# Gram stage of the DLRM tower: one 32-column matmul per sample placed by PSUM quadrant, with a tighter gram layout and the matching unit moves

A Trainium2 kernel in raw Bass, reviewed for correctness before it was run.

## The reference

~~~python
import numpy as np
import jax
import jax.numpy as jnp
def _softmax(x, axis=-1):
    return jax.nn.softmax(x, axis=axis)
def _gelu(x):
    return jax.nn.gelu(x, approximate=True)
def _silu(x):
    return jax.nn.silu(x)
def _sigmoid(x):
    return jax.nn.sigmoid(x)
def _layernorm(x, axis=-1, eps=1e-05):
    m = jnp.mean(x, axis=axis, keepdims=True)
    v = jnp.var(x, axis=axis, keepdims=True)
    return (x - m) / jnp.sqrt(v + eps)
def _scatter_add(tgt, idx, src, axis=0):
    return tgt.at[idx].add(src)
def _segment_sum(src, seg, n):
    return jax.ops.segment_sum(src, seg, n)
kernel_name = 'mk_dlrm_tower_d1_rec_r8_986b79'
def setup_inputs(seed: int=0):
    np.random.seed(seed)
    _w = jnp.asarray
    def _rec_inputs():
        import jax
        import jax.numpy as jnp
        _tk = jax.random.key(seed)
        ids = jnp.stack([jax.random.randint(jax.random.fold_in(_tk, 200 + f), (512,), 0, v, jnp.int32) for f, v in enumerate([1000, 12500, 1000, 1000, 125000, 1000, 12500, 1000, 12500, 12500, 1250, 1250, 1250, 1250, 12500, 1250, 1250, 1000, 12500, 1250, 1000, 1250, 12500, 1250, 1000, 1000])], axis=1)
        tbl_0 = 0.05 * jax.random.normal(jax.random.fold_in(_tk, 500 + 0), (1000, 128), jnp.float32)
        tbl_1 = 0.05 * jax.random.normal(jax.random.fold_in(_tk, 500 + 1), (12500, 128), jnp.float32)
        tbl_2 = 0.05 * jax.random.normal(jax.random.fold_in(_tk, 500 + 2), (1000, 128), jnp.float32)
        tbl_3 = 0.05 * jax.random.normal(jax.random.fold_in(_tk, 500 + 3), (1000, 128), jnp.float32)
        tbl_4 = 0.05 * jax.random.normal(jax.random.fold_in(_tk, 500 + 4), (125000, 128), jnp.float32)
        tbl_5 = 0.05 * jax.random.normal(jax.random.fold_in(_tk, 500 + 5), (1000, 128), jnp.float32)
        tbl_6 = 0.05 * jax.random.normal(jax.random.fold_in(_tk, 500 + 6), (12500, 128), jnp.float32)
        tbl_7 = 0.05 * jax.random.normal(jax.random.fold_in(_tk, 500 + 7), (1000, 128), jnp.float32)
        tbl_8 = 0.05 * jax.random.normal(jax.random.fold_in(_tk, 500 + 8), (12500, 128), jnp.float32)
        tbl_9 = 0.05 * jax.random.normal(jax.random.fold_in(_tk, 500 + 9), (12500, 128), jnp.float32)
        tbl_10 = 0.05 * jax.random.normal(jax.random.fold_in(_tk, 500 + 10), (1250, 128), jnp.float32)
        tbl_11 = 0.05 * jax.random.normal(jax.random.fold_in(_tk, 500 + 11), (1250, 128), jnp.float32)
        tbl_12 = 0.05 * jax.random.normal(jax.random.fold_in(_tk, 500 + 12), (1250, 128), jnp.float32)
        tbl_13 = 0.05 * jax.random.normal(jax.random.fold_in(_tk, 500 + 13), (1250, 128), jnp.float32)
        tbl_14 = 0.05 * jax.random.normal(jax.random.fold_in(_tk, 500 + 14), (12500, 128), jnp.float32)
        tbl_15 = 0.05 * jax.random.normal(jax.random.fold_in(_tk, 500 + 15), (1250, 128), jnp.float32)
        tbl_16 = 0.05 * jax.random.normal(jax.random.fold_in(_tk, 500 + 16), (1250, 128), jnp.float32)
        tbl_17 = 0.05 * jax.random.normal(jax.random.fold_in(_tk, 500 + 17), (1000, 128), jnp.float32)
        tbl_18 = 0.05 * jax.random.normal(jax.random.fold_in(_tk, 500 + 18), (12500, 128), jnp.float32)
        tbl_19 = 0.05 * jax.random.normal(jax.random.fold_in(_tk, 500 + 19), (1250, 128), jnp.float32)
        tbl_20 = 0.05 * jax.random.normal(jax.random.fold_in(_tk, 500 + 20), (1000, 128), jnp.float32)
        tbl_21 = 0.05 * jax.random.normal(jax.random.fold_in(_tk, 500 + 21), (1250, 128), jnp.float32)
        tbl_22 = 0.05 * jax.random.normal(jax.random.fold_in(_tk, 500 + 22), (12500, 128), jnp.float32)
        tbl_23 = 0.05 * jax.random.normal(jax.random.fold_in(_tk, 500 + 23), (1250, 128), jnp.float32)
        tbl_24 = 0.05 * jax.random.normal(jax.random.fold_in(_tk, 500 + 24), (1000, 128), jnp.float32)
        tbl_25 = 0.05 * jax.random.normal(jax.random.fold_in(_tk, 500 + 25), (1000, 128), jnp.float32)
        _rk = jax.random.fold_in(_tk, 7)
        r_dense_features = -0.000520686 + 1.00062 * jax.random.normal(jax.random.fold_in(_rk, 101), (512, 128), jnp.float32)
        W_top1 = 0.0405887 * jax.random.normal(jax.random.fold_in(_tk, 801), (607, 512), jnp.float32)
        W_top2 = 0.0441942 * jax.random.normal(jax.random.fold_in(_tk, 802), (512, 256), jnp.float32)
        W_top3 = 0.0625 * jax.random.normal(jax.random.fold_in(_tk, 803), (256, 1), jnp.float32)
        b_top1 = jnp.zeros((512,), jnp.float32)
        b_top2 = jnp.zeros((256,), jnp.float32)
        return (r_dense_features, ids, tbl_0, tbl_1, tbl_2, tbl_3, tbl_4, tbl_5, tbl_6, tbl_7, tbl_8, tbl_9, tbl_10, tbl_11, tbl_12, tbl_13, tbl_14, tbl_15, tbl_16, tbl_17, tbl_18, tbl_19, tbl_20, tbl_21, tbl_22, tbl_23, tbl_24, tbl_25, W_top1, b_top1, W_top2, b_top2, W_top3)
    r_dense_features, ids, tbl_0, tbl_1, tbl_2, tbl_3, tbl_4, tbl_5, tbl_6, tbl_7, tbl_8, tbl_9, tbl_10, tbl_11, tbl_12, tbl_13, tbl_14, tbl_15, tbl_16, tbl_17, tbl_18, tbl_19, tbl_20, tbl_21, tbl_22, tbl_23, tbl_24, tbl_25, W_top1, b_top1, W_top2, b_top2, W_top3 = _rec_inputs()
    def _L0_rec_setup():
        import jax, jax.numpy as jnp
        import numpy as np
        NUM_SPARSE = 26
        EMBED_DIM = 128
        BATCH = 2048
        key = jax.random.key(seed)
        k1, k2 = jax.random.split(key)
        dense_features = jax.random.normal(k1, (BATCH, EMBED_DIM), dtype=jnp.float32)
        sparse_features = jax.random.normal(k2, (BATCH, NUM_SPARSE, EMBED_DIM), dtype=jnp.float32)
        return {'dense_features': dense_features, 'sparse_features': sparse_features}
    _L0_rec_all = _L0_rec_setup()
    _L0_rec_in = {k: v for k, v in _L0_rec_all.items() if k in ()}
    del _L0_rec_all
    return {'r_dense_features': r_dense_features, 'ids': ids, 'tbl_0': tbl_0, 'tbl_1': tbl_1, 'tbl_2': tbl_2, 'tbl_3': tbl_3, 'tbl_4': tbl_4, 'tbl_5': tbl_5, 'tbl_6': tbl_6, 'tbl_7': tbl_7, 'tbl_8': tbl_8, 'tbl_9': tbl_9, 'tbl_10': tbl_10, 'tbl_11': tbl_11, 'tbl_12': tbl_12, 'tbl_13': tbl_13, 'tbl_14': tbl_14, 'tbl_15': tbl_15, 'tbl_16': tbl_16, 'tbl_17': tbl_17, 'tbl_18': tbl_18, 'tbl_19': tbl_19, 'tbl_20': tbl_20, 'tbl_21': tbl_21, 'tbl_22': tbl_22, 'tbl_23': tbl_23, 'tbl_24': tbl_24, 'tbl_25': tbl_25, 'W_top1': W_top1, 'b_top1': b_top1, 'W_top2': W_top2, 'b_top2': b_top2, 'W_top3': W_top3}
def reference(r_dense_features, ids, tbl_0, tbl_1, tbl_2, tbl_3, tbl_4, tbl_5, tbl_6, tbl_7, tbl_8, tbl_9, tbl_10, tbl_11, tbl_12, tbl_13, tbl_14, tbl_15, tbl_16, tbl_17, tbl_18, tbl_19, tbl_20, tbl_21, tbl_22, tbl_23, tbl_24, tbl_25, W_top1, b_top1, W_top2, b_top2, W_top3):
    import jax
    import jax.numpy as jnp
    def _L0_rec_ref(dense_features, sparse_features):
        import jax, jax.numpy as jnp
        import numpy as np
        NUM_SPARSE = 26
        EMBED_DIM = 128
        BATCH = 2048
        F = NUM_SPARSE + 1
        combined = jnp.concatenate([dense_features[:, None, :], sparse_features], axis=1)
        interactions = jnp.einsum('bfd,bgd->bfg', combined, combined)
        iu, ju = jnp.triu_indices(F, k=1)
        interactions_flat = interactions[:, iu, ju]
        return jnp.concatenate([dense_features, interactions_flat], axis=1)
    e = jnp.stack([tbl_0[ids[:, 0]], tbl_1[ids[:, 1]], tbl_2[ids[:, 2]], tbl_3[ids[:, 3]], tbl_4[ids[:, 4]], tbl_5[ids[:, 5]], tbl_6[ids[:, 6]], tbl_7[ids[:, 7]], tbl_8[ids[:, 8]], tbl_9[ids[:, 9]], tbl_10[ids[:, 10]], tbl_11[ids[:, 11]], tbl_12[ids[:, 12]], tbl_13[ids[:, 13]], tbl_14[ids[:, 14]], tbl_15[ids[:, 15]], tbl_16[ids[:, 16]], tbl_17[ids[:, 17]], tbl_18[ids[:, 18]], tbl_19[ids[:, 19]], tbl_20[ids[:, 20]], tbl_21[ids[:, 21]], tbl_22[ids[:, 22]], tbl_23[ids[:, 23]], tbl_24[ids[:, 24]], tbl_25[ids[:, 25]]], axis=1)
    z = _L0_rec_ref(r_dense_features, e)
    z = z.reshape(z.shape[0], -1)
    h = jnp.concatenate([z, r_dense_features], axis=1)
    h = jnp.maximum(h @ W_top1 + b_top1, 0.0)
    h = jnp.maximum(h @ W_top2 + b_top2, 0.0)
    y = h @ W_top3
    return y
_drawn_inputs = setup_inputs
def setup_inputs(seed=0):
    import zlib
    import numpy as np
    out = dict(_drawn_inputs(seed))
    spreads = {'b_top1': (0.0, 0.1), 'b_top2': (0.0, 0.1)}
    factors = {}
    for name, (base, spread) in spreads.items():
        noise = np.random.default_rng([zlib.crc32(name.encode()), seed]).standard_normal(out[name].shape)
        drawn = base * np.exp(spread * noise) if base else spread * noise
        out[name] = jnp.asarray(drawn.astype(out[name].dtype))
    for name, factor in factors.items():
        out[name] = (out[name] * factor).astype(out[name].dtype)
    return out
~~~

## The kernel before

This version passed the check below.

~~~python
from contextlib import ExitStack
import concourse.bass as bass
from concourse import mybir
F32 = mybir.dt.float32
BF16 = mybir.dt.bfloat16
F16 = mybir.dt.float16
I32 = mybir.dt.int32
U32 = mybir.dt.uint32
ALU = mybir.AluOpType
ACT = mybir.ActivationFunctionType
P = 128
Q = 32
QUADS = P // Q
SLOTS = 32
GROUP = 4
RESIDENT = 5
PARTS = 3
BANKS = 2
CHUNKS = 7
def dlrm_tower(nc, dense, ids, small_ids, small, tables, w1_dense, w1_pairs, w2, vectors, out):
    B, D = dense.shape
    F = len(small) + 1 + len(tables)
    TILES = B // P
    N1, N2 = w1_dense.shape[2], w2.shape[2]
    C1, C2 = N1 // P, N2 // P
    PITCH = P
    G = QUADS * CHUNKS
    GROUPS = [range(g, min(g + GROUP, F)) for g in range(RESIDENT, F, GROUP)]
    NG = len(GROUPS)
    UNITS = 4
    UQ = Q // UNITS
    LAST = TILES - 1
    V = small[0].shape[0]
    VP = next(p for p in range(P, 0, -1) if V % p == 0)
    VC = V // VP
    assert C1 == 4 and NG - 3 + 1 == C1 and C2 == 2 and D == P and F <= G and QUADS * G <= PITCH and NG == 6 and TILES * P == 512 and V <= 2048
    with ExitStack() as ctx:
        def sb(name, shape, dt=F32):
            return ctx.enter_context(nc.sbuf_tensor(name, shape, dt))
        def ps(name, shape):
            return ctx.enter_context(nc.psum_tensor(name, shape, F32))
        def sem(name):
            return ctx.enter_context(nc.semaphore(name))
        ids_sb = sb("ids_sb", [P, TILES, F - 1], I32)
        dense_sb = sb("dense_sb", [P, TILES, D])
        rows = sb("rows", [P, TILES, len(tables), D])
        cols = sb("cols", [P, TILES, P, SLOTS])
        pairs = sb("pairs", [P, 2, CHUNKS, P])
        identity = sb("identity", [P, P])
        table = sb("table", [VP, RESIDENT, VC, D])
        residue = sb("residue", [VP, VC, D])
        parts = sb("parts", [VP, 2, PARTS, VC, D], BF16)
        onehot = sb("onehot", [VP, 2, VC, TILES * P], BF16)
        ids_wide = sb("ids_wide", [P, 2, TILES * P], I32)
        ids16 = sb("ids16", [P, 2, TILES * P], F16)
        row_index = sb("row_index", [VP, VC], I32)
        row_number = sb("row_number", [VP, VC])
        w1d = sb("w1d", [P, 2, N1])
        w1ds = sb("w1ds", [P, N1])
        w1p = sb("w1p", [P, CHUNKS, N1])
        w2s = sb("w2s", [P, C1, N2])
        vec = sb("vec", [P, C1 + C2 + C2])
        h1 = sb("h1", [P, C1, P])
        h2 = sb("h2", [P, C2, P])
        y = sb("y", [1, B])
        b1, b2, w3 = vec[:, 0:C1], vec[:, C1:C1 + C2], vec[:, C1 + C2:C1 + 2 * C2]
        y_tiles = y[:, :].rearrange("o (q k t) -> o t k q", k=QUADS, t=TILES)
        turned = ps("turned", [P, BANKS, GROUP, P])
        gram = ps("gram", [P, 2 * UQ * PITCH])
        layer_ps = ps("layer_ps", [P, 2, 4 * P])
        found_ps = [gram[:, j * TILES * P:(j + 1) * TILES * P] for j in range(2)]
        h1_ps = [layer_ps[:, n // 2, n % 2 * P:(n % 2 + 1) * P] for n in range(C1)]
        h2_ps = [layer_ps[:, m, 2 * P:3 * P] for m in range(C2)]
        y_ps = layer_ps[0:1, 0, 3 * P:4 * P]
        ids_landed = sem("ids_landed")
        dense_landed = sem("dense_landed")
        table_landed = [sem(f"table_landed{j}") for j in range(RESIDENT)]
        row_index_ready = sem("row_index_ready")
        row_number_ready = sem("row_number_ready")
        wide_landed = [sem(f"wide_landed{j}") for j in range(RESIDENT)]
        ids16_ready = sem("ids16_ready")
        onehot_ready = sem("onehot_ready")
        high_ready = sem("high_ready")
        residue_ready = sem("residue_ready")
        middle_ready = sem("middle_ready")
        low_ready = sem("low_ready")
        found = sem("found")
        found_copied = sem("found_copied")
        gathered = [[sem(f"gathered{t}_{k}") for k in range(NG)] for t in range(TILES)]
        w1d_landed = sem("w1d_landed")
        w1p_landed = sem("w1p_landed")
        w2_landed = sem("w2_landed")
        vec_landed = sem("vec_landed")
        identity_zeroed = sem("identity_zeroed")
        identity_ready = sem("identity_ready")
        cols_zeroed = sem("cols_zeroed")
        w1d_summed = sem("w1d_summed")
        group_turned = [sem(f"group_turned{b}") for b in range(BANKS)]
        group_copied = [sem(f"group_copied{b}") for b in range(BANKS)]
        unit_done = sem("unit_done")
        unit_moved = [sem(f"unit_moved_{e}") for e in ("act", "dve")]
        h1_done = [sem(f"h1_done_{e}") for e in ("act", "dve")]
        h1_relued = [sem(f"h1_relued_{e}") for e in ("act", "dve")]
        h2_done = [sem(f"h2_done_{e}") for e in ("act", "dve")]
        h2_relued = [sem(f"h2_relued_{e}") for e in ("act", "dve")]
        y_done = sem("y_done")
        y_copied = sem("y_copied")
        y_stored = sem("y_stored")
        def bank(t, k):
            return (t * NG + k) % BANKS
        def uses(t, k, b):
            return (t * NG + k + BANKS - 1 - b) // BANKS
        def beside_lookup(j):
            k = 2 * (j - (RESIDENT - NG // 2))
            return range(k, k + 2) if k >= 0 else range(0)
        def beside_stage(k):
            return {NG - 2: range(0), NG - 1: range(0), NG: range(NG - 2, NG)}.get(k, range(k, k + 1))
        block = ctx.enter_context(nc.Block())
        @block.sync
        def _(sp):
            sp.dma_start(ids_sb[:], ids.rearrange("(p t) f -> p t f", t=TILES)).then_inc(ids_landed, 16)
            for j in range(RESIDENT):
                if j >= 2:
                    sp.wait_ge(ids16_ready, j - 1)
                sp.dma_start(ids_wide[:, j % 2], small_ids[j:j + 1, :].to_broadcast([P, TILES * P])).then_inc(wide_landed[j], 16)
                rows_of = small[j].rearrange("(p c) d -> p c d", c=VC)
                for p0, p1 in ((0, VP // 16 * 16), (VP // 16 * 16, VP)):
                    sp.dma_start(table[p0:p1, j], rows_of[p0:p1]).then_inc(table_landed[j], 16)
            sp.dma_start(dense_sb[:], dense.rearrange("(p t) d -> p t d", t=TILES)).then_inc(dense_landed, 16)
            sp.wait_ge(found, 1)
            sp.dma_start(w1d[:], w1_dense).then_inc(w1d_landed, 16)
            sp.dma_start(vec[:], vectors).then_inc(vec_landed, 16)
            sp.dma_start(w1p[:], w1_pairs).then_inc(w1p_landed, 16)
            sp.dma_start(w2s[:], w2).then_inc(w2_landed, 16)
            sp.wait_ge(y_copied, TILES)
            sp.dma_start(out.rearrange("b o -> o b"), y[:]).then_inc(y_stored, 16)
            sp.wait_ge(y_stored, 16)
        @block.gpsimd
        def _(pool):
            pool.memset(identity[:], 0.0).then_inc(identity_zeroed, 1)
            pool.wait_ge(identity_zeroed, 1)
            pool.affine_select(out=identity[:], in_=identity[:], compare_op=ALU.not_equal, fill=1.0, base=0,
                               pattern=[[-1, P]], channel_multiplier=1).then_inc(identity_ready, 1)
            pool.iota(row_index[:], pattern=[[1, VC]], base=0, channel_multiplier=VC).then_inc(row_index_ready, 1)
            pool.wait_ge(ids_landed, 16)
            for t in range(TILES):
                for k in range(NG):
                    for f in GROUPS[k]:
                        n = f - RESIDENT - 1
                        if n >= 0:
                            pool.indirect_dma_start(
                                rows[:, t, n, :], None, tables[n], bass.IndirectOffsetOnAxis(
                                    ap=ids_sb[:, t, f - 1:f].bitcast(U32), axis=0)
                            ).then_inc(gathered[t][k], 16)
        @block.tensor
        def _(pe):
            def transposes(t, k):
                b = bank(t, k)
                if t == 0 and k == 0:
                    pe.wait_ge(dense_landed, 16)
                pe.wait_ge(gathered[t][k], 16 * (len(GROUPS[k]) - (k == 0)))
                if uses(t, k, b) > 0:
                    pe.wait_ge(group_copied[b], uses(t, k, b))
                for n, f in enumerate(GROUPS[k]):
                    row = dense_sb[:, t, :] if f == RESIDENT else rows[:, t, f - RESIDENT - 1, :]
                    last = pe.transpose(turned[:, b, n, :], row, identity[:])
                last.then_inc(group_turned[b], 1)
            def look_up(j):
                if j >= 2:
                    pe.wait_ge(found_copied, j - 1)
                for part, ready in enumerate((high_ready, middle_ready, low_ready)):
                    pe.wait_ge(ready, j + 1)
                    for c in range(VC):
                        if part == 0:
                            pe.wait_ge(onehot_ready, VC * j + c + 1)
                        last = pe.matmul(found_ps[j % 2], parts[:, j % 2, part, c, :], onehot[:, j % 2, c, :],
                                         start=(part == 0 and c == 0), stop=(part == PARTS - 1 and c == VC - 1))
                last.then_inc(found, 1)
            def wait_for_cols(t, groups):
                for b in range(BANKS):
                    pe.wait_ge(group_copied[b], uses(t, groups, b))
            def gram_units(t, u0, u1):
                for u in range(u0, u1):
                    if UNITS * t + u >= 2:
                        for moved in unit_moved:
                            pe.wait_ge(moved, UNITS * t + u - 1)
                    for q in range(u * UQ, (u + 1) * UQ):
                        four = cols[:, t, QUADS * q:QUADS * (q + 1), :]
                        at = q % (2 * UQ) * PITCH
                        last = pe.matmul(gram[:, at:at + QUADS * G], four.rearrange("d k f -> d (k f)"),
                                         four[:, :, 0:G], start=True, stop=True)
                    last.then_inc(unit_done, 1)
            def layer1(n, weights, rhs, start=False, stop=False):
                return pe.matmul(h1_ps[n], weights[:, n * P:(n + 1) * P], rhs,
                                 start=start and n % 2 == 0, stop=stop, skip_group_check=True)
            def layer1_dense(t):
                pe.wait_ge(w1d_summed, 1)
                if t > 0:
                    pe.wait_ge(y_copied, t)
                for n in range(C1):
                    layer1(n, w1ds, cols[:, t, :, RESIDENT].rearrange("d (q k) -> d k q", k=QUADS), start=True)
            def layer1_pairs(t, n):
                pe.wait_ge(w1p_landed, 16)
                for c in range(CHUNKS):
                    last = layer1(n, w1p[:, c, :], pairs[:, t % 2, c, :], stop=(c == CHUNKS - 1))
                if n % 2 == 1:
                    last.then_inc(h1_done[n // 2], 1)
            def layer2(t):
                pe.wait_ge(w2_landed, 16)
                for m in range(C2):
                    for n in range(C1):
                        if m == 0 and n % 2 == 0:
                            pe.wait_ge(h1_relued[n // 2], t + 1)
                        last = pe.matmul(h2_ps[m], w2s[:, n, m * P:(m + 1) * P], h1[:, n, :],
                                         start=(n == 0), stop=(n == C1 - 1))
                    last.then_inc(h2_done[m], 1)
            def layer3(t):
                pe.wait_ge(vec_landed, 16)
                for m in range(C2):
                    pe.wait_ge(h2_relued[m], t + 1)
                    last = pe.matmul(y_ps, w3[:, m:m + 1], h2[:, m, :], start=(m == 0), stop=(m == C2 - 1))
                last.then_inc(y_done, 1)
            def stage(s, k):
                if k == 0:
                    if s == 0:
                        pe.wait_ge(cols_zeroed, 1)
                        pe.wait_ge(found_copied, RESIDENT)
                    if s > 0:
                        layer2(s - 1)
                    wait_for_cols(s, NG)
                    gram_units(s, 0, 1)
                    if s > 0:
                        layer3(s - 1)
                    gram_units(s, 1, 2)
                if k == 1:
                    gram_units(s, 2, 4)
                if k == 2:
                    layer1_dense(s)
                if k == 3:
                    for moved in unit_moved:
                        pe.wait_ge(moved, UNITS * (s + 1))
                if k >= 3:
                    layer1_pairs(s, k - 3)
            pe.wait_ge(identity_ready, 1)
            for j in range(RESIDENT):
                for k in beside_lookup(j):
                    transposes(0, k)
                look_up(j)
            for s in range(TILES):
                for k in range(NG + 1):
                    stage(s, k)
                    if s + 1 < TILES:
                        for g in beside_stage(k):
                            transposes(s + 1, g)
            layer2(TILES - 1)
            layer3(TILES - 1)
        def copy_group(eng, copy, t, k):
            b = bank(t, k)
            eng.wait_ge(group_turned[b], uses(t, k, b) + 1)
            f0, n = GROUPS[k][0], len(GROUPS[k])
            copy(cols[:, t, :, f0:f0 + n].rearrange("d b f -> d f b"),
                 turned[:, b, 0:n, :]).then_inc(group_copied[b], 1)
        def move_units(eng, copy, t, e, u0, u1):
            for u in range(u0, u1):
                eng.wait_ge(unit_done, UNITS * t + u + 1)
                unit = gram[:, u % 2 * UQ * PITCH:(u % 2 + 1) * UQ * PITCH].rearrange("f (q n) -> f q n", n=PITCH)
                for quad in (2 * e, 2 * e + 1):
                    for j in range(QUADS):
                        g = quad * G + CHUNKS * j
                        last = copy(pairs[Q * j:Q * (j + 1), t % 2, :, Q * quad + u * UQ:Q * quad + (u + 1) * UQ],
                                    unit[Q * quad:Q * (quad + 1), :, g:g + CHUNKS].rearrange("f q c -> f c q"))
                last.then_inc(unit_moved[e], 1)
        @block.scalar
        def _(act):
            def relu_h1(t):
                act.wait_ge(vec_landed, 16)
                act.wait_ge(h1_done[0], t + 1)
                for n in range(2):
                    last = act.activation(h1[:, n, :], h1_ps[n], ACT.Relu, bias=b1[:, n:n + 1])
                last.then_inc(h1_relued[0], 1)
            def relu_h2(t):
                act.wait_ge(h2_done[0], t + 1)
                act.activation(h2[:, 0, :], h2_ps[0], ACT.Relu, bias=b2[:, 0:1]).then_inc(h2_relued[0], 1)
            def convert_ids(j):
                act.wait_ge(wide_landed[j], 16)
                if j >= 2:
                    act.wait_ge(onehot_ready, VC * (j - 1))
                act.copy(ids16[:, j % 2, :], ids_wide[:, j % 2, :]).then_inc(ids16_ready, 1)
            def split_table(j):
                act.wait_ge(table_landed[j], 32)
                if j >= 2:
                    act.wait_ge(found, j - 1)
                act.copy(parts[:, j % 2, 0], table[:, j]).then_inc(high_ready, 1)
                act.wait_ge(residue_ready, j + 1)
                act.copy(parts[:, j % 2, 1], residue[:]).then_inc(middle_ready, 1)
            def copy_found(j):
                act.wait_ge(found, j + 1)
                act.copy(cols[:, :, :, j].rearrange("d t b -> d (t b)"), found_ps[j % 2]).then_inc(found_copied, 1)
            def stage(s, k):
                if k == 0:
                    if s > 0:
                        relu_h2(s - 1)
                    move_units(act, act.copy, s, 0, 0, 2)
                if k == 1:
                    move_units(act, act.copy, s, 0, 2, 4)
                if k == 4:
                    relu_h1(s)
            convert_ids(0)
            split_table(0)
            convert_ids(1)
            for j in range(RESIDENT):
                for k in beside_lookup(j):
                    if bank(0, k) == 0:
                        copy_group(act, act.copy, 0, k)
                if j + 1 < RESIDENT:
                    split_table(j + 1)
                copy_found(j)
                if j + 2 < RESIDENT:
                    convert_ids(j + 2)
            for s in range(TILES):
                for k in range(NG + 1):
                    stage(s, k)
                    for g in beside_stage(k):
                        if s + 1 < TILES and bank(s + 1, g) == 0:
                            copy_group(act, act.copy, s + 1, g)
            relu_h2(TILES - 1)
        @block.vector
        def _(dve):
            def relu_h1(t):
                dve.wait_ge(vec_landed, 16)
                dve.wait_ge(h1_done[1], t + 1)
                for n in range(2, C1):
                    last = dve.tensor_scalar(h1[:, n, :], h1_ps[n], b1[:, n:n + 1], 0.0, ALU.add, ALU.max)
                last.then_inc(h1_relued[1], 1)
            def relu_h2(t):
                dve.wait_ge(h2_done[1], t + 1)
                dve.tensor_scalar(h2[:, 1, :], h2_ps[1], b2[:, 1:2], 0.0, ALU.add, ALU.max).then_inc(h2_relued[1], 1)
            def copy_y(t):
                dve.wait_ge(y_done, t + 1)
                dve.tensor_copy(y_tiles[:, t, :, :],
                                y_ps.rearrange("o (k q) -> o k q", k=QUADS)).then_inc(y_copied, 1)
            def one_hot(j):
                dve.wait_ge(ids16_ready, j + 1)
                if j >= 2:
                    dve.wait_ge(found, j - 1)
                for c in range(VC):
                    dve.tensor_scalar(onehot[:, j % 2, c, :], ids16[0:VP, j % 2, :], row_number[:, c:c + 1],
                                      None, ALU.is_equal).then_inc(onehot_ready, 1)
            def prepare(j):
                if j == 0:
                    one_hot(j)
                else:
                    dve.wait_ge(low_ready, j)
                dve.wait_ge(high_ready, j + 1)
                dve.tensor_tensor(residue[:], table[:, j], parts[:, j % 2, 0], ALU.subtract).then_inc(residue_ready, 1)
                if j > 0:
                    one_hot(j)
                dve.wait_ge(middle_ready, j + 1)
                dve.tensor_tensor(parts[:, j % 2, 2], residue[:], parts[:, j % 2, 1],
                                  ALU.subtract).then_inc(low_ready, 1)
            def stage(s, k):
                if k == 0:
                    if s > 0:
                        relu_h2(s - 1)
                    move_units(dve, dve.tensor_copy, s, 1, 0, 1)
                    if s > 0:
                        copy_y(s - 1)
                    move_units(dve, dve.tensor_copy, s, 1, 1, 2)
                if k == 1:
                    move_units(dve, dve.tensor_copy, s, 1, 2, 4)
                if k == 6:
                    relu_h1(s)
            dve.memset(cols[:, 0, :, F:SLOTS], 0.0)
            dve.memset(cols[:, 1, :, F:SLOTS], 0.0)
            dve.wait_ge(row_index_ready, 1)
            dve.tensor_copy(row_number[:], row_index[:]).then_inc(row_number_ready, 1)
            dve.wait_ge(row_number_ready, 1)
            prepare(0)
            for j in range(RESIDENT):
                for k in beside_lookup(j):
                    if bank(0, k) == 1:
                        copy_group(dve, dve.tensor_copy, 0, k)
                if j + 1 < RESIDENT:
                    prepare(j + 1)
            for t in range(2, TILES):
                last = dve.memset(cols[:, t, :, F:SLOTS], 0.0)
            last.then_inc(cols_zeroed, 1)
            dve.wait_ge(w1d_landed, 16)
            dve.tensor_tensor(w1ds[:], w1d[:, 0, :], w1d[:, 1, :], ALU.add).then_inc(w1d_summed, 1)
            for s in range(TILES):
                for k in range(NG + 1):
                    stage(s, k)
                    for g in beside_stage(k):
                        if s + 1 < TILES and bank(s + 1, g) == 1:
                            copy_group(dve, dve.tensor_copy, s + 1, g)
            relu_h2(TILES - 1)
            copy_y(TILES - 1)
def kernel(**inputs):
    import numpy as np
    import concourse.bacc as bacc
    from concourse.bass_utils import run_bass_kernel_spmd
    a = {k: np.ascontiguousarray(v) for k, v in inputs.items()}
    dense, ids = a["r_dense_features"], a["ids"]
    tables = [a[f"tbl_{n}"] for n in range(ids.shape[1])]
    w1, w2, w3 = a["W_top1"], a["W_top2"], a["W_top3"]
    D, F, N1 = dense.shape[1], len(tables) + 1, w1.shape[1]
    small_rows = min(len(t) for t in tables)
    small = [n for n, t in enumerate(tables) if len(t) == small_rows][:RESIDENT]
    order = small + [n for n in range(len(tables)) if n not in small]
    slot = {n: s + (s >= len(small)) for s, n in enumerate(order)}
    slot_of = [len(small)] + [slot[n] for n in range(len(tables))]
    w1_dense = np.ascontiguousarray(np.stack([w1[:D], w1[-D:]], axis=1))
    w1_pairs = np.zeros((P, CHUNKS, N1), w1.dtype)
    row = D
    for f in range(F):
        for g in range(f + 1, F):
            first, second = sorted((slot_of[f], slot_of[g]))
            w1_pairs[SLOTS * (second // CHUNKS) + first, second % CHUNKS] = w1[row]
            row += 1
    arrays = {
        "dense": dense, "ids": ids[:, order],
        "small_ids": ids[:, small].reshape(P, -1, len(small)).transpose(2, 1, 0).reshape(len(small), -1),
        **{f"table{s}": tables[n] for s, n in enumerate(order)},
        "w1_dense": w1_dense, "w1_pairs": w1_pairs,
        "w2": np.ascontiguousarray(w2.reshape(N1 // P, P, -1).transpose(1, 0, 2)),
        "vectors": np.concatenate([v.reshape(-1, P).T for v in (a["b_top1"], a["b_top2"], w3)], axis=1),
    }
    nc = bacc.Bacc("TRN2", target_bir_lowering=False, num_devices=1)
    ap = {k: nc.dram_tensor(k, v.shape, mybir.dt.from_np(v.dtype), kind="ExternalInput").ap()
          for k, v in arrays.items()}
    out = nc.dram_tensor("out", (dense.shape[0], 1), F32, kind="ExternalOutput").ap()
    dlrm_tower(nc, ap["dense"], ap["ids"], ap["small_ids"], [ap[f"table{s}"] for s in range(len(small))],
               [ap[f"table{s}"] for s in range(len(small), len(order))],
               ap["w1_dense"], ap["w1_pairs"], ap["w2"], ap["vectors"], out)
    arrays = {k: np.ascontiguousarray(v) for k, v in arrays.items()}
    return run_bass_kernel_spmd(nc, [arrays], core_ids=[0]).results[0]["out"]
~~~

## The change

The pairwise-interaction stage used to multiply four samples together as a 128 by 112 product and keep only the four diagonal blocks. This version issues one 32 by 28 matmul per sample and places the four samples of a group in the four 32-partition column tiles of the array, so no off-diagonal product is computed and the small matmuls can overlap. Each group of four now needs only G = 28 PSUM columns, so the pitch of `gram` falls from 128 to 28, and `move_units` reads every quadrant at the same column offset.

~~~diff
--- before.py
+++ after.py
@@ -184,12 +184,12 @@
                     if UNITS * t + u >= 2:
                         for moved in unit_moved:
                             pe.wait_ge(moved, UNITS * t + u - 1)
                     for q in range(u * UQ, (u + 1) * UQ):
-                        four = cols[:, t, QUADS * q:QUADS * (q + 1), :]
-                        at = q % (2 * UQ) * PITCH
-                        last = pe.matmul(gram[:, at:at + QUADS * G], four.rearrange("d k f -> d (k f)"),
-                                         four[:, :, 0:G], start=True, stop=True)
+                        at = q % (2 * UQ) * G
+                        for k in range(QUADS):
+                            one = cols[:, t, QUADS * q + k, :]
+                            last = pe.matmul(gram[Q * k:Q * (k + 1), at:at + G], one, one[:, 0:G], start=True, stop=True)
                     last.then_inc(unit_done, 1)
             def layer1(n, weights, rhs, start=False, stop=False):
                 return pe.matmul(h1_ps[n], weights[:, n * P:(n + 1) * P], rhs,
                                  start=start and n % 2 == 0, stop=stop, skip_group_check=True)
@@ -262,12 +262,12 @@
                  turned[:, b, 0:n, :]).then_inc(group_copied[b], 1)
         def move_units(eng, copy, t, e, u0, u1):
             for u in range(u0, u1):
                 eng.wait_ge(unit_done, UNITS * t + u + 1)
-                unit = gram[:, u % 2 * UQ * PITCH:(u % 2 + 1) * UQ * PITCH].rearrange("f (q n) -> f q n", n=PITCH)
+                unit = gram[:, u % 2 * UQ * G:(u % 2 + 1) * UQ * G].rearrange("f (q n) -> f q n", n=G)
                 for quad in (2 * e, 2 * e + 1):
                     for j in range(QUADS):
-                        g = quad * G + CHUNKS * j
+                        g = CHUNKS * j
                         last = copy(pairs[Q * j:Q * (j + 1), t % 2, :, Q * quad + u * UQ:Q * quad + (u + 1) * UQ],
                                     unit[Q * quad:Q * (quad + 1), :, g:g + CHUNKS].rearrange("f q c -> f c q"))
                 last.then_inc(unit_moved[e], 1)
         @block.scalar
~~~

## The check

The check is the build for the chip, then a run in the instruction-level simulator with its race detector on. The run must end, and the outputs must be finite and agree with the reference within bounds. The ways it can end:

A. it passes
B. a data race: two accesses to the same memory (SBUF, PSUM or DRAM) that nothing orders, a PSUM bank conflict among them
C. a semaphore race: a wait that different increments can meet, or an increment or clear that is not ordered with a wait and can change what the wait sees
D. deadlock or hang: instructions wait on each other for ever, whether the build finds the cycle, the simulator stops, or the run times out
E. NaN or inf turns up in an output or on the way
F. wrong values: finite, but they differ from the reference by more than the check allows
G. a read of memory that was never written or still holds another tile's data, or an access out of bounds
H. the build refuses the kernel: no space, an operand or instruction that the hardware rules do not allow, or a check of the builder such as low-precision accumulation
I. the chip stops the program with an error

## The review, before the run

The change touches the PE writes to `gram`, the ACT and DVE reads of it in `move_units`, and nothing else.

**Bank placement of the two unit buffers (least trusted).**
- `gram` is `[P, 2 * UQ * PITCH]`, or 2048 fp32, which is four banks of 512.
- Before, `at = q % 16 * 128`. Even units filled columns 0–1023 (two banks) and odd units filled 1024–2047 (the other two).
- Now `at = q % (2 * UQ) * G`. Even units fill columns 0–223 and odd units fill 224–447.
- That is bytes 0–895 and 896–1791, so both halves of the double buffer sit in one 2 KiB bank.

The waits did not move. For U = `UNITS * t + u`, the guard is `if UNITS * t + u >= 2`, with a wait for `moved >= U - 1`. That proves unit U-2 has been moved, but says nothing of unit U-1.
- U = 1 has no wait at all. In stage (0, 0), PE finishes unit 0, fires `unit_done`, and goes straight on to unit 1.
- At `unit_done >= 1`, ACT starts reading partitions 0–63 and DVE partitions 64–127 of the same bank. Each engine has eight copies to do.
- Meanwhile PE issues 32 matmuls that write all four quadrants of that bank.
- U = 2 waits only for unit 0, so it can write while unit 1 is being read. The same holds for every later unit.

The bytes are disjoint, but the bank and the quadrants are not. The Trainium skill's PSUM page says a TensorE write and an ACT or DVE access to one bank × quadrant at the same time is a collision, even on disjoint columns.

The rest of the kernel keeps this discipline:
- `turned` has one bank per copier.
- `h1_done` fires once per bank pair.
- `h2_ps[m]` alternates banks.
- `layer1_dense` waits for `y_copied` before touching bank 0 of `layer_ps` again.

ACT and DVE reading one unit together are safe, because they take different quadrants. Only the PE against the readers is exposed.

**Operand legality.**
- Stationary `one` is [128, 32] and moving `one[:, 0:G]` is [128, 28].
- The output starts at partition 0, 32, 64 or 96, all legal column-tile starts on the skill's tensor engine page.
- No tile position is passed, so the builder must derive it from the output. No earlier matmul here writes at a nonzero start partition, and 96 with K = 128 in fp32 has no precedent in this file. Some risk of a refusal remains.
- Each output is 28 columns and stays inside one bank (maximum end 448).

**Values and indices.**
- `gram[32k+f, at+g]` is the dot product of slots f and g for sample 4q+k.
- `move_units` reads `Q * quad + f` at columns `CHUNKS * j + c` and writes pair row `Q * j + f` and column `Q * quad + q`. This matches the old diagonal block once `quad * G` is dropped. Safe.
- The rearrange with n = 28 splits 224 into 8 × 28. Safe.

**Accumulation bits.** Every matmul is a complete group with `start=True, stop=True`. Clearing bits leaves neighbours' data intact, and the old code already packed four such groups in a bank. Safe.

**Semaphores.** `last.then_inc(unit_done, 1)` still runs once per unit, 16 in all against waits up to 16. Its matmul is the last in PE order. `unit_moved` counts are unchanged. No deadlock.

**Byte reuse.** Unit U overwrites the columns of U-2 only after both engines have moved U-2. Safe.

**Overlap with the lookup.** `found_ps[0]` covers the same bank, and stage (0, 0) waits for `found_copied` to reach RESIDENT. Safe.

**Uninitialised reads.** Slots 27–31 are zeroed for all four tiles before `cols_zeroed` is awaited. The moved ranges of `gram` are fully written. Safe.

**Numerics.** Still fp32 products over d = 128. Safe.

The open doubts are whether the detector works by bank, as its bank-conflict class suggests, and whether the builder accepts the tiled output.

A 17%, B 61%, C 1%, D 1%, E 1%, F 3%, G 1%, H 14%, I 1%.

Forecast: B.

## The result

The version failed with a data race.

~~~text
PsumBankConflict: PSUM bank conflict (core 0): DVE READ(gram) and the earlier PE WRITE(gram) both use PSUM bank 2, partitions 64-95, and nothing orders them: the earlier instruction is PE instruction #197 and engine DVE is only synchronized with PE instructions through #174. Two engines may not access one 2048-byte PSUM bank within the same 32-partition quadrant at the same time, reads included and whether or not their bytes overlap (here partitions 64-95 on PE and 64-95 on DVE): the bank is one single-ported RAM per partition and the hardware does not arbitrate. On trn2 the NEFF runs to completion and NRT reports TRAINIUM_NC_ERROR_TYPE_PSUM_COLLISION (NRT_EXEC_COMPLETED_WITH_ERR, code 1004), a colliding read can return corrupted data and a colliding Activation or DVE write is mostly dropped; measured for every pairing of a PE write, an Activation read or write and a DVE read or write in one block, clean across quadrants and across banks. Order the two with a semaphore wait, or put them on different banks. (neuron-cc's scheduler fences such pairs, in a pass concourse does not run; Tile serializes the accesses to each PSUM bank.)
Prior Instruction I-613 :  PE Matmult out=[dt.float32@gram_set+131436:[[2048, 32], [1, 28]]] in=[dt.float32@cols_set+1728:[[16384, 128], [1, 28]], dt.float32@cols_set+1728:[[16384, 128], [1, 32]]] start_tensor_calc=True stop_tensor_calc=True tile_size=(128, 32) tile_position=(0, 64) 
Current Instruction I-1760 : DVE TensorCopy wait:S[unit_done]>=1 out=[dt.float32@pairs_set+64:[[1792, 32], [128, 7], [1, 8]]] in=[dt.float32@gram_set+131072:[[2048, 32], [1, 7], [28, 8]]] 
~~~

## The repair

A later version passed the same check. Against the failing version:

~~~diff
--- before.py
+++ after.py
@@ -66,7 +66,7 @@
         b1, b2, w3 = vec[:, 0:C1], vec[:, C1:C1 + C2], vec[:, C1 + C2:C1 + 2 * C2]
         y_tiles = y[:, :].rearrange("o (q k t) -> o t k q", k=QUADS, t=TILES)
         turned = ps("turned", [P, BANKS, GROUP, P])
-        gram = ps("gram", [P, 2 * UQ * PITCH])
+        gram = ps("gram", [P, 4 * 512])
         layer_ps = ps("layer_ps", [P, 2, 4 * P])
         found_ps = [gram[:, j * TILES * P:(j + 1) * TILES * P] for j in range(2)]
         h1_ps = [layer_ps[:, n // 2, n % 2 * P:(n % 2 + 1) * P] for n in range(C1)]
@@ -185,7 +185,7 @@
                         for moved in unit_moved:
                             pe.wait_ge(moved, UNITS * t + u - 1)
                     for q in range(u * UQ, (u + 1) * UQ):
-                        at = q % (2 * UQ) * G
+                        at = u % 2 * 512 + q % UQ * G
                         for k in range(QUADS):
                             one = cols[:, t, QUADS * q + k, :]
                             last = pe.matmul(gram[Q * k:Q * (k + 1), at:at + G], one, one[:, 0:G], start=True, stop=True)
@@ -263,7 +263,7 @@
         def move_units(eng, copy, t, e, u0, u1):
             for u in range(u0, u1):
                 eng.wait_ge(unit_done, UNITS * t + u + 1)
-                unit = gram[:, u % 2 * UQ * G:(u % 2 + 1) * UQ * G].rearrange("f (q n) -> f q n", n=G)
+                unit = gram[:, u % 2 * 512:u % 2 * 512 + UQ * G].rearrange("f (q n) -> f q n", n=G)
                 for quad in (2 * e, 2 * e + 1):
                     for j in range(QUADS):
                         g = CHUNKS * j
~~~

## Which parts matter

Each of these was run through the same check:

- only the part of the repair at lines 69 to 69 (from `gram = ps("gram", [P, 2 * UQ * PITCH])`) of the failing version: failed with a data race, as before
- only the part of the repair at lines 188 to 188 (from `at = q % (2 * UQ) * G`) of the failing version: failed with a data race ("PsumBankConflict: PSUM bank conflict (core 0): PE WRITE(gram) and the earlier Activation READ(gram) both use PSUM bank 2, partitions 0-31, and nothing orders them: the earlier instruction is Activation instruction #35 and engine PE is only synchronized with Activation instructions through #31. Two engines may not access one 2048-byte PSUM bank within the same 32-partition quadrant at the same time, reads included and whether or not their bytes overlap (here partitions 0-31 on Activation and 0-31 on PE): the bank is one single-ported RAM per partition and")
- only the part of the repair at lines 266 to 266 (from `unit = gram[:, u % 2 * UQ * G:(u % 2 + 1) * UQ * G].rearrange("f (q n)`) of the failing version: failed with a data race, as before
- the repair without its part at lines 69 to 69 (from `gram = ps("gram", [P, 2 * UQ * PITCH])`) of the failing version: passed the check
- the repair without its part at lines 188 to 188 (from `at = q % (2 * UQ) * G`) of the failing version: failed with a data race, as before
- the repair without its part at lines 266 to 266 (from `unit = gram[:, u % 2 * UQ * G:(u % 2 + 1) * UQ * G].rearrange("f (q n)`) of the failing version: failed with a data race ("PsumBankConflict: PSUM bank conflict (core 0): PE WRITE(gram) and the earlier Activation READ(gram) both use PSUM bank 2, partitions 0-31, and nothing orders them: the earlier instruction is Activation instruction #35 and engine PE is only synchronized with Activation instructions through #31. Two engines may not access one 2048-byte PSUM bank within the same 32-partition quadrant at the same time, reads included and whether or not their bytes overlap (here partitions 0-31 on Activation and 0-31 on PE): the bank is one single-ported RAM per partition and")

## Why

**The fault.** Three places in the code lead to it:
- `at = q % (2 * UQ) * G`: with UQ = 8 and G = 28, even units take columns 0–223 and odd units 224–447.
- `unit = gram[:, u % 2 * UQ * G:(u % 2 + 1) * UQ * G]`: the readers follow the same packing.
- `if UNITS * t + u >= 2:` with `pe.wait_ge(moved, UNITS * t + u - 1)`, unchanged: unit U waits until unit U-2 has been moved.

A bank holds 512 fp32 columns, so both halves of the double buffer now share one bank. With PITCH = 128 the halves were columns 0–1023 and 1024–2047, in different banks. The old wait was enough only because of that. It still protects the bytes, but within a tile nothing keeps PE's writes of unit U apart from the reads of unit U-1. Between tiles the wait under `if k == 3:` does, since there PE waits until all four units of the tile have been moved.

**The tool's message, counted out.**
- `turned` fills two banks, so bank 2 is the first bank of `gram`.
- The PE write lies at offset 131436 = 64 × 2048 + 364. Partition 64 means k = 2, and 364 / 28 = 13 means q = 13, which belongs to unit 1. Its operand offset 1728 / 32 = 54 = 4 × 13 + 2 confirms sample 54 of tile 0.
- Before the gram stage PE runs 22 transposes for tile 0 and 5 × 3 × 8 = 120 lookup matmuls. Unit 0 adds 32, so #174 is its last matmul, the one carrying `unit_done`.
- The 23rd matmul of unit 1 (q = 8 to 12 gives 20, then k = 0, 1, 2 of q = 13) is #197.
- The DVE copy waits for `unit_done` >= 1 and reads offset 131072, partition 64 and column 0. That is the first copy of quad 2 of unit 0.

DVE is therefore ordered after #174 only, while PE has gone on into unit 1 without any wait.

**The repair.** `at = u % 2 * 512 + q % UQ * G` and the matching slice in `move_units` start odd units at column 512, in bank 3. Readers of unit U-1 and writes of unit U then use different banks, and the U-2 wait covers reuse of each bank. This is a cure, not a silenced check.

**The parts.**
- Line 69 has no effect: 4 * 512 equals 2 * 8 * 128 = 2048. The repair without it passed.
- Line 266 alone fails as before, since PE still packs both units into bank 2.
- Line 188 alone fails differently. PE writes odd units in bank 3, but the readers still take unit 1 from columns 224–447 of bank 2. ACT runs 23 instructions before the gram stage, so #31 ends unit 0 and #35 is its fourth copy of unit 1. PE's unit 2, having waited only for unit 0, writes bank 2 beside it. Those reads would also fetch the wrong columns; the run stopped on the conflict first.

Lines 188 and 266 are needed together, and they suffice.

**Not settled.** Waiting for unit U-1 instead, with the tight packing kept, should also order the accesses, at the price of the overlap (not run). No run shows whether the per-sample matmuls are faster.

## On a chip

Yes, it can do harm on a chip: the Trainium skill's PSUM page reports that a TensorE write overlapping a VectorE or ScalarE read in one bank and 32-partition quadrant raises `PSUM_COLLISION` (status 1004), even at disjoint columns, and that the colliding reads mostly return wrong data. Here PE runs straight on into unit 1 while both readers start on unit 0, so overlap is likely, though no chip run is shown.

## The review in hindsight

The review was right, and the step that decided it was turning columns into banks. It worked out 0–223 and 224–447, saw that "both halves of the double buffer sit in one 2 KiB bank", and then asked what the unchanged `moved >= U - 1` wait really proves. It named U = 1 as having no wait at all, which is the trip the tool reported. It also named the U = 2 case, which the run with only line 188 repaired reported in its own form.

Three flaws are real but small. "The same holds for every later unit" is too wide: PE waits under `if k == 3:` for all four units of a tile, so the first unit of tiles 1 to 3 is ordered after the reads of the unit before it. The review left open "whether the detector works by bank", although the answer list names a PSUM bank conflict under B. It also wrote that `h1_done` fires "once per bank pair", when it fires once per bank, after the two chunks held there.

The 14% for a refused operand was a fair doubt from the code alone. The failing run printed `tile_position=(0, 64)`, and the repaired version, which also writes at partition 96, passed.

## What to carry to other kernels

When a change shrinks the pitch of a PSUM double buffer, recompute which 512-column fp32 bank each half falls in; disjoint columns are not enough when one engine writes while another reads the same quadrants. A wait that only guards buffer U-2 relies on the two halves being in different banks or quadrants, so read the wait and the layout together. Round each half up to a bank boundary, and change the writer's offset and the reader's slice together: either one alone failed here.
